# A change to a kernel

A Trainium2 kernel in raw Bass. Each change is traced through the code before it is run; then its result is given, and at the end why.

## The inputs

From the reference program:

~~~python
kernel_name = 'mk_early_fusion_embed_d1_tok_img768_r4_2223f8'
~~~

The reference program's inputs, by name, type and shape:

~~~text
x: float32 [32, 3, 84, 84]
x_txt: int32 [32, 128]
L0_tok_conv_w: float32 [192, 3, 16, 16]
L0_tok_conv_b: float32 [192]
L0_tok_pos_table: float32 [1024, 192]
L0_txt_turns: float32 [50257, 8]
L0_txt_poly_coeffs: float32 [8, 5, 192]
L0_txt_pos_table: float32 [512, 192]
L0_txt_ln_gamma: float32 [192]
L0_txt_ln_beta: float32 [192]
L0_attn_qkv_w: float32 [576, 192]
L0_attn_qkv_b: float32 [576]
L0_attn_proj_w: float32 [192, 192]
L0_attn_proj_b: float32 [192]
L0_ffn_Wg: float32 [3, 192]
L0_ffn_W1: float32 [3, 192, 768]
L0_ffn_b1: float32 [3, 768]
L0_ffn_W2: float32 [3, 768, 192]
L0_ffn_b2: float32 [3, 192]
~~~

## The kernel

This version passes the check below. Parts that the changes do not touch are left out, as marked.

~~~python
from contextlib import ExitStack
import numpy as np
import concourse.bass as bass
from concourse import mybir
ALU = mybir.AluOpType
ACT = mybir.ActivationFunctionType
F32 = mybir.dt.float32
BF16 = mybir.dt.bfloat16
I16 = mybir.dt.int16
I32 = mybir.dt.int32
AX = mybir.AxisListType.X
RMAX = bass.bass_isa.ReduceOp.max
P = 128
B, NI, NT = 32, 25, 128
N = NI + NT
# ... lines 16 to 22 left out
H, HD = 12, 16
HT = H // 4
RT = H + HT
# ... lines 26 to 28 left out
BIG = 3.0e38
# ... lines 30 to 34 left out
def ds(start, size):
    return bass.ds(start, size)
class Ctx:
    def __init__(self, nc, stack, dram):
        self.nc, self.stack, self.d = nc, stack, dram
    def sb(self, name, shape, dt=F32, stack=None):
        return (stack or self.stack).enter_context(self.nc.sbuf_tensor(name, shape, dt))
    def ps(self, name, shape, dt=F32, stack=None):
        return (stack or self.stack).enter_context(self.nc.psum_tensor(name, shape, dt))
    def sem(self, name):
        return self.stack.enter_context(self.nc.semaphore(name))
def embed(k, m):
    nc, d = k.nc, k.d
    Hres, xnT, ident = m["H"], m["xnT"], m["ident"]
    with ExitStack() as st:
        sb = lambda n, s, t=F32: k.sb(n, s, t, st)
# ... lines 51 to 62 left out
        in_img, in_small, in_ids = k.sem("in_img"), k.sem("in_small"), k.sem("in_ids")
        gathered = [k.sem(f"gathered{i}") for i in range(4)]
        iden = k.sem("iden")
        img_acc, img_out = k.sem("img_acc"), k.sem("img_out")
        pows, featT_ps, featT_sb, emb_acc, emb_out = (k.sem(x) for x in ("pows", "featT_ps", "featT_sb", "emb_acc", "emb_out"))
        lnv, lnroot, lnroot2, lnv2 = (k.sem(x) for x in ("lnv", "lnroot", "lnroot2", "lnv2"))
        st1, st2 = ([k.sem(f"{x}{y}") for y in ("stats", "aggr", "kept", "passed")] for x in "ab")
        xn_free, xn_done, xt_ps, xt_out = (k.sem(x) for x in ("xn_free", "xn_done", "xt_ps", "xt_out"))
        with nc.Block() as block:
            @block.sync
            def _(sp):
                sp.dma_start(ids[:, :], d["ids"]).then_inc(in_ids, 16)
                sp.dma_start(wimg[:, :, :], d["wimg"]).then_inc(in_img, 16)
                sp.dma_start(patches[:, :, :], d["patches"]).then_inc(in_img, 16)
                for t, n in ((posimg, "posimg"), (convb, "convb"), (postxt, "postxt"), (gamma, "gamma"), (beta, "beta"), (coef, "coef")):
                    sp.dma_start(t[:, :], d[n]).then_inc(in_small, 16)
            @block.gpsimd
            def _(pool):
                pool.memset(ident[:, :], 0.0).then_inc(iden, 1)
                pool.wait_ge(iden, 1)
                pool.affine_select(out=ident[:, :], in_=ident[:, :], compare_op=ALU.not_equal, fill=1.0,
                                   base=0, pattern=[[-1, P]], channel_multiplier=1).then_inc(iden, 1)
                pool.wait_ge(in_ids, 16)
                for b in range(B):
                    pool.indirect_dma_start(out=raw[:, b, :], out_offset=None, in_=d["turns"],
                                            in_offset=bass.IndirectOffsetOnAxis(ap=ids[:, b:b + 1], axis=0)
                                            ).then_inc(gathered[b // 8], 16)
            @block.tensor
            def _(pe):
                pe.sem_inc(featT_ps, 1)
                pe.sem_inc(xt_ps, 2)
# ... lines 94 to 126 left out
            def _(act):
                act.sem_inc(featT_sb, 1)
                act.sem_inc(xt_out, 4)
                with act.Fori(0, G) as g:
                    for u in range(2):
                        act.wait_ge(featT_ps, g * 2 + u + 2)
                        act.activation(featT[:, u, :], ptr[:, u, 0:P], ACT.Copy).then_inc(featT_sb, 1)
# ... lines 134 to 137 left out
                with act.Fori(0, G) as g:
                    act.wait_ge(xt_ps, g * 2 + 3)
                    for kt in range(2):
                        act.activation(
                            xnT[0:CK[kt], kt, ds(g * 4 * N, 4 * N)].rearrange("p (v n) -> p v n", n=N)[:, :, 0:NT],
                            ptr[0:CK[kt], kt, :].rearrange("p (v n) -> p v n", n=P), ACT.Copy).then_inc(xt_out, 1)
                    act.wait_ge(xt_ps, g * 2 + 4)
                    for kt in range(2):
                        act.activation(
                            xnT[0:CK[kt], kt, ds(g * 4 * N, 4 * N)].rearrange("p (v n) -> p v n", n=N)[:, :, NT:N],
                            pemb[0:CK[kt], kt, 0:P].rearrange("p (v n) -> p v n", n=32)[:, :, ID:32], ACT.Copy).then_inc(xt_out, 1)
            @block.vector
            def _(v):
                link = chained(v, k.sem("embed_chain"))
# ... lines 152 to 167 left out
                v.sem_inc(emb_out, 1)
                with v.Fori(0, G) as g:
                    for u in range(2):
                        v.wait_ge(featT_ps, g * 2 + u + 1)
                        v.tensor_copy(featT[:, 2 + u, :], feat[:, ds(g * 4 + 2 * u, 2), :].rearrange("p b f -> p (b f)")).then_inc(pows, 1)
                        v.wait_ge(emb_acc, g * 2 + u + 1)
                        v.tensor_tensor(Hres[:, ds(g * 4 + 2 * u, 2), :], pemb[:, :, 0:C], pos2, ALU.add).then_inc(emb_out, 1)
                v.wait_ge(emb_out, B // 2 + 1)
                norm_stats(v, Hres, stat, mv4, mv, B // 4, st1)
                def rsqrt(n, e, ready, rooted):
                    v.tensor_scalar(mv[:, 0:n, 1], mv[:, 0:n, 1], e, None, ALU.add).then_inc(ready, 1)
# ... lines 179 to 183 left out
                ln_a, ln_b = k.sem("ln_a"), k.sem("ln_b")
                with v.Fori(0, G) as g:
                    for w in range(4):
                        v.tensor_scalar(Hres[:, g * 4 + w, :], Hres[:, g * 4 + w, :], mv[:, g * 4 + w, 0:1],
                                        rstd[:, ds(g * 4 + w, 1)], ALU.subtract, ALU.mult).then_inc(ln_a, 1)
# ... lines 189 to 196 left out
                with v.Fori(0, G) as g:
# ... lines 198 to 202 left out
                    v.tensor_scalar(xn[:, 1, 0, :], Hres[:, g + B, :], mv[:, g + B, 0:1],
                                    rstd[:, ds(g + B, 1)], ALU.subtract, ALU.mult).then_inc(xn_done, 1)
def wait_apart(eng, sem, value, passed):
    eng.wait_ge(sem, value)
    eng.sem_inc(passed, 1)
def chained(eng, sem):
    seq = [0]
    def link(ins):
        seq[0] += 1
        ins.then_inc(sem, 1)
        eng.wait_ge(sem, seq[0])
# ... lines 214 to 221 left out
def quant_inputs(k, m):
    nc, d = k.nc, k.d
    xnT, ident, xqT, wqT = m["xnT"], m["ident"], m["xqT"], m["wqT"]
    with ExitStack() as st:
        sb = lambda n, s, t=F32: k.sb(n, s, t, st)
# ... lines 227 to 229 left out
        mm1, mm2 = sb("mm1", [P, 2]), sb("mm2", [P, 2])
# ... lines 231 to 236 left out
        in_w, chmm, lns, cs_raw, csd, csps, xr, xred, wready, wps, wcp, chain = (
            k.sem(x) for x in ("in_w", "chmm", "lns", "cs_raw", "csd", "csps", "xr", "xred", "wready", "wps", "wcp", "scale_chain"))
        with nc.Block() as block:
            @block.sync
            def _(sp):
                for t, n in ((wc, "wc"), (wp, "wp"), (wd, "wd")):
                    sp.dma_start(t[:, :, :], d[n]).then_inc(in_w, 16)
                sp.dma_start(m["biasp"][:, :], d["biasp"]).then_inc(in_w, 16)
                sp.dma_start(m["biasd"][:, :], d["biasd"]).then_inc(in_w, 16)
                sp.wait_ge(in_w, 80)
            @block.gpsimd
            def _(pool):
                pool.wait_ge(xr, 1)
                pool.partition_all_reduce(mm2[:, :], mm1[:, :], P, RMAX).then_inc(xred, 1)
            @block.scalar
            def _(act):
                act.wait_ge(chmm, 1)
                act.activation(lng[:, :], cs[:, :], ACT.Ln).then_inc(lns, 1)
                act.activation(lnw[:, :], wmax[:, :], ACT.Ln).then_inc(lns, 1)
                act.wait_ge(cs_raw, 1)
                act.activation(cs[:, :], lng[:, :], ACT.Exp).then_inc(lns, 1)
            @block.tensor
            def _(pe):
                pe.wait_ge(csd, 1)
                for kt in range(2):
                    mm = pe.matmul(pcs[:, kt * P:kt * P + CK[kt]], ones[:, :], diag[:, kt, 0:CK[kt]], start=True, stop=True)
                mm.then_inc(csps, 1)
                pe.wait_ge(wready, 1)
                for kt in range(2):
                    pe.wait_ge(wready, 1)
                    for t in range(8):
                        mm = pe.transpose(pw[:, kt, t * P:(t + 1) * P], wpb[:, t, kt * P:kt * P + P], identb[:, :])
                    mm.then_inc(wps, 1)
                pe.wait_ge(wcp, 2)
                for kt in range(2):
                    mm = pe.transpose(pw[:, kt, 0:P], wpb[:, 8, kt * P:kt * P + P], identb[:, :])
                mm.then_inc(wps, 1)
            @block.vector
            def _(v):
# ... lines 276 to 303 left out
                v.tensor_reduce(mm1[:, :], ext[:, :, :], AX, ALU.max).then_inc(xr, 1)
# ... lines 305 to 340 left out
def range_h(k, m):
    nc = k.nc
    xqT, wqT = m["xqT"], m["wqT"]
    NCH, W = 24, T // 24
    with ExitStack() as st:
        sb = lambda n, s, t=F32: k.sb(n, s, t, st)
        top, low = sb("top", [P, 5, NCH]), sb("low", [P, 5, NCH])
        hm, mm1, mm2 = sb("hm", [P, 2, 5]), sb("hm1", [P, 2]), sb("hm2", [P, 2])
        ph = k.ps("ph", [P, 2, 6, 256], F32, st)
        prod, seen, hr, hred, chain = (k.sem(x) for x in ("h_prod", "h_seen", "hr", "hred", "h_chain"))
        with nc.Block() as block:
            @block.tensor
            def _(pe):
                with pe.Fori(0, NCH // 2) as i:
                    for u in range(2):
                        pe.wait_ge(seen, i * 4 + 2 * u + 2)
                        for t in range(5):
                            for kt in range(2):
                                mm = pe.matmul(ph[:, u, t, 0:W], m["wdT"][:, kt, t * P:(t + 1) * P],
                                               xqT[:, kt, ds(i * (2 * W) + u * W, W)], start=(kt == 0), stop=(kt == 1))
                        mm.then_inc(prod, 1)
            @block.gpsimd
            def _(pool):
                pool.wait_ge(hr, 1)
                pool.partition_all_reduce(mm2[:, :], mm1[:, :], P, RMAX).then_inc(hred, 1)
            @block.vector
            def _(v):
                link = chained(v, chain)
                v.sem_inc(seen, 4)
                with v.Fori(0, NCH // 2) as i:
                    for u in range(2):
                        v.wait_ge(prod, i * 2 + u + 1)
                        v.tensor_reduce(top[:, :, ds(i * 2 + u, 1)], ph[:, u, 0:5, 0:W], AX, ALU.max).then_inc(seen, 1)
                        v.tensor_reduce(low[:, :, ds(i * 2 + u, 1)], ph[:, u, 0:5, 0:W], AX, ALU.min).then_inc(seen, 1)
                v.wait_ge(seen, 4 + 2 * NCH)
                link(v.tensor_reduce(hm[:, 0, :], top[:, :, :], AX, ALU.max))
                link(v.tensor_reduce(hm[:, 1, :], low[:, :, :], AX, ALU.min))
                link(v.tensor_tensor(hm[:, :, :], hm[:, :, :], m["ad"][:, :].unsqueeze(1).to_broadcast([P, 2, 5]), ALU.mult))
                link(v.tensor_tensor(hm[:, :, :], hm[:, :, :], m["biasd"][:, :].unsqueeze(1).to_broadcast([P, 2, 5]), ALU.add))
                link(v.tensor_reduce(mm1[:, 0:1], hm[:, 0, :], AX, ALU.max))
                v.tensor_reduce(mm1[:, 1:2], hm[:, 1, :], AX, ALU.min, negate=True).then_inc(hr, 1)
                v.wait_ge(hred, 1)
                quant_params(v, link, mm2, m["qh"])
                link(v.tensor_scalar(m["ap"][:, :], m["ap"][:, :], m["qh"][:, 1:2], None, ALU.mult))
                link(v.tensor_scalar(m["biasp"][:, :], m["biasp"][:, :], m["qh"][:, 1:2], None, ALU.mult))
def quant_qkv(k, m):
    nc, d = k.nc, k.d
    xqT, xqI, wqT, qk, vt, vi = (m[x] for x in ("xqT", "xqI", "wqT", "qk", "vt", "vi"))
    NCH, W = B // 2, 2 * N
    with ExitStack() as st:
        sb = lambda n, s, t=F32: k.sb(n, s, t, st)
# ... lines 392 to 395 left out
        q_prod, q_int, q_done, diag_ok, row_ps, v_prod, v_scaled, v_int, v_done, vrows, zeroed = (
            k.sem(x) for x in ("q_prod", "q_int", "q_done", "diag_ok", "row_ps", "v_prod", "v_scaled", "v_int", "v_done", "vrows", "v_zeroed"))
        with nc.Block() as block:
            @block.tensor
            def _(pe):
# ... lines 401 to 405 left out
                with pe.Fori(0, NCH) as i:
                    for u in range(2):
                        pe.wait_ge(q_int, i * 6 + 3 * u + 3)
                        for t in range(3):
                            for kt in range(2):
                                mm = pe.matmul(pq[:, u, t, 0:W], wqT[:, kt, (3 * u + t) * P:(3 * u + t + 1) * P],
                                               xqT[:, kt, ds(i * W, W)], start=(kt == 0), stop=(kt == 1))
# ... lines 413 to 418 left out
                with pe.Fori(0, B // 4) as i:
                    for u in range(2):
                        pe.wait_ge(v_scaled, i * 2 + u + 1)
                        for w in range(2):
                            mm = v_product(u, w, lambda kt: xqT[:, kt, ds(i * 4 * N + (2 * u + w) * N, NT)])
# ... lines 424 to 430 left out
            def _(act):
                with act.Fori(0, NCH) as i:
                    for u in range(2):
                        act.wait_ge(q_prod, i * 2 + u + 1)
                        act.wait_ge(q_done, i * 6 + 3 * u + 3)
                        for t in range(3):
                            j = 3 * u + t
                            act.activation(qi[:, u, t, :], pq[:, u, t, 0:W], ACT.Identity, scale=m["ap"][:, j:j + 1],
                                           bias=m["biasp"][:, j:j + 1]).then_inc(q_int, 1)
            @block.gpsimd
            def _(pool):
                pool.memset(vt[:, :, :], 0.0).then_inc(zeroed, 1)
                pool.memset(vi[:, :, :], 0.0).then_inc(zeroed, 1)
                pool.sem_inc(q_done, 6)
            @block.vector
            def _(v):
                link = chained(v, k.sem("v_chain"))
                v.sem_inc(q_int, 6)
                v.sem_inc(v_scaled, 2)
# ... lines 450 to 454 left out
                v.sem_inc(diag_ok, 1)
# ... lines 456 to 459 left out
                with v.Fori(0, NCH) as i:
                    for u in range(2):
                        for t in range(3):
                            v.wait_ge(q_int, i * 6 + 3 * u + t + 7)
                            v.tensor_scalar(qk[:, ds(i * 2, 2), 3 * u + t, :], qi[:, u, t, :].rearrange("p (b n) -> p b n", n=N), cap, None, ALU.min).then_inc(q_done, 1)
                v.wait_ge(zeroed, 2)
# ... lines 466 to 475 left out
                with v.Fori(0, B // 4) as i:
                    for u in range(2):
                        v_quant(u, i * 2 + u, vt[:, ds(i * 4 + 2 * u, 2), :])
                for u in range(G // 2):
                    v_quant(u % 2, B // 2 + u, vi[:, 2 * u:2 * u + 2, :])
                v.wait_ge(v_done, (B + G) // 2)
# ... lines 482 to 496 stand in the diff
    def load(self, sp, n, u):
        self.free(sp, n, u)
        for j in range(4):
            r = slice(32 * j, 32 * j + 32)
            sp.dma_start(self.kb[r, u, :, j, :], self.m["qk"][r, n, HT:2 * HT, :]).then_inc(self.loaded[u], 16)
            if not self.placing:
                sp.dma_start(self.qb[r, u, :, j, :], self.m["qk"][r, n, 0:HT, IW:N]).then_inc(self.loaded[u], 16)
    def place(self, pool, n, u):
        self.free(pool, n, u)
        for j in range(4):
            r = slice(32 * j, 32 * j + 32)
            ins = pool.tensor_copy(self.qb[r, u, :, j, :], self.m["qk"][r, n, 0:HT, IW:N])
        ins.then_inc(self.placed, 1)
    def ready(self, pe, n, half, u):
        pe.wait_ge(self.loaded[u], (half + 1) * (64 if self.placing else 128))
        if self.placing:
            pe.wait_ge(self.placed, n + 1)
    def scores_at(self, pe, n, u, i, bank):
        qk = self.m["qk"]
        for w in range(3):
            t, j = divmod(3 * i + w, 4)
            lhs, rhs = (qk[:, n, t, 0:NT], self.kb[:, u, t, j, :]) if t < HT else \
                (self.qb[:, u, w, :, :].rearrange("p j n -> p (j n)"), qk[:, n, HT + w, :])
            mm = pe.matmul(bank[:, w * N:(w + 1) * N], lhs, rhs, start=True, stop=True)
        mm.then_inc(self.scored, 1)
def range_scores(k, m):
# ... lines 523 to 549 stand in the diff
                    for u in range(2):
# ... lines 551 to 556 stand in the diff
                        dst = vbd.rearrange("p (g c) t j f -> p g c t j f", c=4)[32 * j:32 * j + 32, :, c, :, j, :]
                        src = m["vi"].rearrange("p g (t j f) -> p g t j f", j=4, f=32)[32 * c:32 * c + 32, :, :, j, :]
# ... lines 559 to 589 stand in the diff
                v.tensor_scalar(mm1[:, :], mm1[:, :], con[:, 0:1], None, ALU.mult).then_inc(sr, 1)
                v.wait_ge(sred, 1)
                quant_params(v, link, mm2, qa)
                inv = qa[:, 1:2]
                c = lambda i: con[:, i:i + 1]
                link(v.tensor_scalar(c(0), c(0), inv, None, ALU.mult))
                link(v.tensor_scalar(c(1), inv, 0.6931, 0.5, ALU.mult, ALU.add))
# ... lines 597 to 610 left out
                link(v.tensor_scalar(flat(rmax), flat(rmax), c(0), None, ALU.mult))
                link(v.tensor_scalar(flat(rmax), flat(rmax), ROUND, ROUND, ALU.add, ALU.subtract))
                link(v.tensor_scalar(flat(rmax), flat(rmax), qa[:, 3:4], None, ALU.min))
                link(v.tensor_scalar(c(0), c(0), -1.0, None, ALU.mult))
def attention(k, m):
    NB = RT // 3
    HALF = 8
# ... lines 618 to 624 stand in the diff
        oct_, pw = sb("octave", [P, RT, N], I16), sb("pow2", [P, RT, N], I16)
        ex, ph = sb("expo", [P, 2, RT, N]), sb("p_floor", [P, RT, N], I16)
        tot, inv, cap = sb("total", [P, RT]), sb("inv_total", [P, RT]), sb("top_weight", [P, RT])
        step = sb("octave_step", [P, P], BF16)
        pt, pi = sb("p_text", [P, RT, P], BF16), sb("p_image", [P, RT, 32], BF16)
        ptT, piT, pjT = sb("pT_text", [P, H, N], BF16), sb("pT_image", [P, HT, P], BF16), sb("pT_both", [P, HT, 32], BF16)
        vs = sb("v_stage", [P, 3 * P], BF16)
        banks, rem = k.ps("at_banks", [P, 3, 512], F32, st), k.ps("at_rem", [P, 2, 512], F32, st)
        pT, po = k.ps("at_pT", [P, 2, 1024], BF16, st), k.ps("at_out", [P, 512], F32, st)
        sem = lambda *names: (k.sem("at_" + y) for y in names)
        step_done, evicted, clipped, oct_done, pw_done, rem_done, sq_done = sem("step_done", "evicted", "clipped", "oct_done", "pw_done", "rem_done", "sq_done")
        e_done, tot_done, inv_done, hit_done, cap_done, w_done, ph_done, f_done = sem("e_done", "tot_done", "inv_done", "hit_done", "cap_done", "w_done", "ph_done", "f_done")
        pi_done, pt_done, pj_done, tr_done, ev_done, pv_done, out_done, vs_done = sem("pi_done", "pt_done", "pj_done", "tr_done", "ev_done", "pv_done", "out_done", "vs_done")
        def steps(eng, body):
            for kk in range(4):
                body(kk // 2, kk % 2)
            with eng.Fori(2, B // 2) as i:
                for kk in range(2):
                    body(i, kk)
            for kk in range(3):
                body(B // 2 + kk // 2, kk % 2)
        def batch(i, kk, lag):
            if isinstance(i, int) and not 0 <= i * 2 + kk - lag < B:
                return None
            return i * 2 + kk - lag, (kk - lag) % 2, i + (kk - lag) // 2
        def first(n, count):
            return isinstance(n, int) and n < count
# ... lines 652 to 658 stand in the diff
                    for u in range(2):
                        s.load(sp, i * 2 + u, u)
            @block.tensor
            def _(pe):
                pe.wait_ge(step_done, 1)
                def scores(n, u, half, which):
                    for b in which:
                        if b == 0:
                            s.ready(pe, n, half, u)
                        if not (first(n, 1) and b < 3):
                            pe.wait_ge(evicted, n * NB + ROOM[b])
                        s.scores_at(pe, n, u, b, banks[:, b % 3, :])
                def body(i, kk):
                    y = batch(i, kk, 3)
                    if y is not None:
                        n, u, _ = y
                        for b in range(NB):
# ... lines 676 to 678 left out
                            if not (first(n, 1) and b < 2):
                                pe.wait_ge(ev_done, n * NB + b - 1)
# ... lines 681 to 683 left out
                            if b == NB - 1:
                                for t in range(HT):
# ... lines 686 to 691 left out
                    if y is not None:
# ... lines 693 to 695 left out
                        for b in range(NB):
                            if not (first(n, 1) and b < 2):
                                pe.wait_ge(sq_done, n * NB + b - 1)
                            tiles = lambda a: a[:, 3 * b:3 * b + 3, :].rearrange("p w n -> p (w n)")
                            out = rem[:, (u + b) % 2, 0:3 * N]
                            pe.matmul(out, identb[:, :], tiles(below), start=True, stop=False)
                            pe.matmul(out, step[:, :], tiles(oct_).bitcast(BF16), start=False, stop=True).then_inc(rem_done, 1)
                    if now is not None:
                        scores(*now, range(3, NB))
                    y = batch(i, kk, 3)
                    if y is not None:
                        n, u, _ = y
                        pe.wait_ge(ev_done, n * NB + NB)
# ... lines 709 to 712 left out
                        for t in range(HT):
                            lhs = vbd[:, n, t, :, :].rearrange("p j f -> p (j f)")
                            pe.matmul(po[:, t * N:t * N + NT], lhs, piT[:, t, :], start=(t == 0), stop=False, skip_group_check=True)
                            pe.matmul(po[:, t * N + NT:(t + 1) * N], lhs, pjT[:, t, ID:32], start=False, stop=False, skip_group_check=True)
                            for j in range(4):
                                h = 4 * t + j
                                mm = pe.matmul(po[32 * j:32 * j + 32, t * N:(t + 1) * N], vs[:, h * 32:h * 32 + 32], ptT[:, h, :],
# ... lines 720 to 728 stand in the diff
                    y = batch(i, kk, 3)
                    if y is not None:
                        n, u, _ = y
                        if not first(n, 1):
                            act.wait_ge(pv_done, n)
                        act.activation(vs[:, :], vt[:, n, :], ACT.Copy).then_inc(vs_done, 1)
                        for b in range(NB):
                            act.wait_ge(tr_done, n * NB + b + 1)
                            slot = (u + b) % 2
                            if b < NB - 1:
                                act.activation(ptT[:, 3 * b:3 * b + 3, 0:NT], pT[:, slot, 0:3 * P].rearrange("p (j n) -> p j n", n=P), ACT.Copy).then_inc(ev_done, 1)
                            else:
                                act.activation(ptT[:, :, NT:N], pT[:, slot, 0:3 * P].rearrange("p (h n) -> p h n", n=32)[:, :, ID:32], ACT.Copy)
                                act.activation(piT[:, :, :], pT[:, slot, 3 * P:6 * P].rearrange("p (j n) -> p j n", n=P), ACT.Copy).then_inc(ev_done, 1)
                    y = batch(i, kk, 1)
                    if y is not None:
# ... lines 745 to 748 left out
                        for b in range(NB):
                            act.wait_ge(rem_done, n * NB + b + 1)
# ... lines 751 to 753 left out
                    if y is not None:
# ... lines 755 to 757 left out
                        for b in range(NB):
                            act.wait_ge(s.scored, n * NB + b + 1)
                            for w in range(3):
                                t = 3 * b + w
                                ins = act.activation(dist[:, t, :], banks[:, b % 3, w * N:(w + 1) * N], ACT.Relu,
                                                     scale=c(0), bias=rmax[:, n, t:t + 1])
                            ins.then_inc(evicted, 1)
                    y = batch(i, kk, 3)
                    if y is not None:
                        n, u, _ = y
                        act.wait_ge(pv_done, n + 1)
                        act.activation(out_f32(m)[:, n, :], po[:, 0:HT * N], ACT.Copy, scale=P_UNIT).then_inc(out_done, 1)
                steps(act, body)
            @block.vector
            def _(v):
                v.tensor_scalar(step[:, :], identb[:, :], c(1), -2.0 ** 118, ALU.mult, ALU.mult).then_inc(step_done, 1)
                halves = (slice(0, HALF), slice(HALF, RT))
                def body(i, kk):
# ... lines 776 to 778 left out
                    if yb is not None:
                        nb, ub, _ = yb
                        e = ex[:, ub]
                        v.wait_ge(sq_done, nb * NB + NB)
                        v.wait_ge(pw_done, nb + 1)
                        for t in range(RT):
                            ins = v.scalar_tensor_tensor(e[:, t, :], e[:, t, :], c(7), pw[:, t, :].bitcast(BF16),
                                                         ALU.add, ALU.mult, accum_out=tot[:, t:t + 1])
                        ins.then_inc(e_done, 1)
                    if yf is not None:
                        v.wait_ge(evicted, nf * NB + NB)
                        if not first(nf, 1):
                            v.wait_ge(rem_done, nf * NB)
# ... lines 792 to 804 left out
                    if yb is not None:
# ... lines 806 to 810 left out
                        flat = lambda a, r: a[:, r, :].rearrange("p w n -> p (w n)")
                        v.wait_ge(cap_done, nb + 1)
                        for half in halves:
                            for t in range(half.start, half.stop):
                                ins = v.tensor_scalar(e[:, t, :], e[:, t, :], inv[:, t:t + 1], cap[:, t:t + 1], ALU.mult, ALU.min)
                            ins.then_inc(w_done, 1)
                        for h, half in enumerate(halves):
                            v.wait_ge(w_done, nb * 2 + h + 1)
                            v.tensor_scalar(flat(ph, half), high(half), 1.5 * 2.0 ** 30, 1.5 * 2.0 ** 30 - 128.0 * 109, ALU.add, ALU.subtract).then_inc(ph_done, 1)
                        for h, half in enumerate(halves):
                            v.wait_ge(ph_done, nb * 2 + h + 1)
                            v.scalar_tensor_tensor(flat(e, half), flat(ph, half).bitcast(BF16), 0.75, flat(e, half), ALU.add, ALU.mult).then_inc(f_done, 1)
                        if not first(nb, 1):
                            v.wait_ge(tr_done, nb * NB)
                        for h, half in enumerate(halves):
                            bits = e[:, half, :].bitcast(I16).rearrange("p w (n two) -> p w n two", two=2)[:, :, :, 1]
                            v.wait_ge(f_done, nb * 2 + h + 1)
                            v.tensor_scalar(pi[:, half, :].bitcast(I16), bits[:, :, IW:N], -128, None, ALU.bitwise_and).then_inc(pi_done, 1)
                            v.tensor_scalar(pt[:, half, :].bitcast(I16), bits[:, :, 0:NT], -128, None, ALU.bitwise_and).then_inc(pt_done, 1)
# ... lines 830 to 832 left out
                        v.transpose(pjT[:, :, :].rearrange("p t n -> p (t n)"), pi[:, H:RT, :].rearrange("p t n -> p (t n)")).then_inc(pj_done, 1)
# ... lines 834 to 836 left out
def project(k, m):
    Hres, ident, identb, qh, qo, qp = (m[x] for x in ("H", "ident", "identb", "qh", "qo", "qp"))
    CH = B // 2
    with ExitStack() as st:
        sb = lambda n, s, t=F32: k.sb(n, s, t, st)
# ... lines 842 to 849 left out
        pw, pr, py = k.ps("pj_pw", [P, 1024], BF16, st), k.ps("pj_pr", [P, 512], F32, st), k.ps("pj_py", [P, 4, 512], F32, st)
        loaded, wready, wps, wdone, rps, red, redd, oq, y_acc, y_mul, y_out = (
            k.sem("pj_" + x) for x in ("loaded", "wready", "wps", "wdone", "rps", "red", "redd", "oq", "y_acc", "y_mul", "y_out"))
        real = out_f32(m)
        with k.nc.Block() as block:
            @block.sync
            def _(sp):
                sp.dma_start(wraw[:, :, :], k.d["wproj"]).then_inc(loaded, 16)
                sp.dma_start(brow[:, :], k.d["projb"]).then_inc(loaded, 16)
                sp.dma_start(pad[:, :], k.d["pad"]).then_inc(loaded, 16)
            @block.gpsimd
            def _(pool):
                for i in range(2):
                    pool.wait_ge(red, i + 1)
                    pool.partition_all_reduce(mm[2 * i + 1][:, :], mm[2 * i][:, :], P, RMAX).then_inc(redd, 1)
# ... lines 865 to 893 left out
            def _(v):
                link = chained(v, k.sem("pj_chain"))
# ... lines 896 to 904 left out
                flat = m["qkflat"].bitcast(F32)
# ... lines 906 to 910 left out
                v.tensor_copy(wT[:, :, :].rearrange("p t n -> p (t n)"), pw[:, 0:HT * 2 * P]).then_inc(wdone, 1)
# ... lines 912 to 916 left out
                o_int = k.sem("pj_o_int")
                v.sem_inc(oq, 1)
                with v.Fori(0, CH // 2) as i:
                    for u in range(2):
# ... lines 921 to 923 left out
                        v.tensor_scalar(o16[:, u, :, :], real[:, ds(b2, 2), :], inv[:, 0:1], qo[:, 3:4], ALU.mult, ALU.min).then_inc(o_int, 1)
                        v.wait_ge(o_int, n + 1)
                        v.tensor_copy(oT[:, :, ds(b2, 2), :].rearrange("p t b n -> p b t n"), o16[:, u, :, :].rearrange("p b (t n) -> p b t n", t=HT)).then_inc(oq, 1)
# ... lines 927 to 930 left out
                v.sem_inc(y_mul, 2)
# ... lines 932 to 943 left out
                flat = lambda a: a[:, :, :].rearrange("p t c -> p (t c)")
                link(v.tensor_reduce(mm[2][:, 0:1], flat(Y), AX, ALU.max))
                link(v.tensor_reduce(mm[2][:, 1:2], flat(Y), AX, ALU.min, negate=True))
                v.sem_inc(red, 1)
# ... lines 948 to 952 left out
def norm_stats(v, rows, stat, mv4, mv, groups, sem):
    stats, aggr, kept, passed = sem
    v.sem_inc(kept, 1)
    with v.Fori(0, groups) as g:
        wait_apart(v, kept, g + 1, passed)
# ... lines 958 to 963 left out
        v.tensor_copy(mv[:, ds(g * 4, 4), :], mv4[:, :, :]).then_inc(kept, 1)
    v.wait_ge(kept, groups + 1)
def ffn_inputs(k, m):
    d, Hres, ident = k.d, m["H"], m["ident"]
    xh, xl, w1h, w1l, w2h, w2l, sel, gw, gwi = (m[x] for x in ("xh", "xl", "w1h", "w1l", "w2h", "w2l", "sel", "gw", "gwi"))
    with ExitStack() as st:
        sb = lambda n, s, t=F32: k.sb(n, s, t, st)
# ... lines 971 to 977 left out
        loaded, var, rooted, xn_done, xt_ps, xt_hi, xt_out, zeroed, gready, gps, eready, edone = (
            k.sem("f_" + x) for x in ("loaded", "var", "rooted", "xn_done", "xt_ps", "xt_hi", "xt_out", "zeroed", "gready", "gps", "eready", "edone"))
        w_hi, st_sems = k.sem("f_w_hi"), [k.sem("f_st" + x) for x in ("stats", "aggr", "kept", "passed")]
# ... lines 981 to 985 left out
        with k.nc.Block() as block:
            @block.sync
            def _(sp):
                sp.dma_start(w1[:, :, :, :], d["w1"]).then_inc(loaded, 16)
                sp.dma_start(w2[:, :, :, :], d["w2"]).then_inc(loaded, 16)
                sp.dma_start(wg[:, :, :], d["wg"]).then_inc(loaded, 16)
                sp.dma_start(m["b2"][:, :, :], d["b2"]).then_inc(loaded, 16)
                sp.dma_start(m["b2c"][:, :, :], d["b2c"]).then_inc(loaded, 16)
            @block.gpsimd
            def _(pool):
                pool.memset(xh[64:P, 1, :], 0.0).then_inc(zeroed, 1)
                pool.memset(xl[64:P, 1, :], 0.0).then_inc(zeroed, 1)
                pool.wait_ge(zeroed, 2)
                pool.memset(xh[64:65, 1, :], 1.0).then_inc(zeroed, 1)
            @block.tensor
            def _(pe):
                pe.sem_inc(xt_ps, 2)
                with pe.Fori(0, G) as g:
                    pe.wait_ge(xn_done, g * 2 + 1)
                    pe.wait_ge(xt_out, g * 4 + 2)
                    for kt in range(2):
                        for w in range(4):
                            mm = pe.transpose(ptx[0:CK[kt], kt, w * P:(w + 1) * P], xn[:, 0, w, kt * P:kt * P + CK[kt]], ident[:, :])
                    mm.then_inc(xt_ps, 1)
                    pe.wait_ge(xn_done, g * 2 + 2)
                    pe.wait_ge(xt_out, g * 4 + 4)
                    for kt in range(2):
                        mm = pe.transpose(pim[0:CK[kt], kt, 0:P], xn[:, 1, 0, kt * P:kt * P + CK[kt]], ident[:, :])
                    mm.then_inc(xt_ps, 1)
                pe.wait_ge(gready, 1)
                for kt in range(2):
                    mm = pe.matmul(pg[:, 0:E * B], ones[:, :], gp[:, kt, :, :].rearrange("p e b -> p (e b)"), start=(kt == 0), stop=(kt == 1))
                mm.then_inc(gps, 1)
            @block.scalar
            def _(act):
                act.wait_ge(var, 1)
                act.activation(root[:, :], mv[:, :, 1], ACT.Sqrt).then_inc(rooted, 1)
                act.wait_ge(loaded, 80)
                act.activation(w1h[:, :, :, :], w1[:, :, :, :], ACT.Copy).then_inc(w_hi, 1)
                act.activation(w2h[:, :, :, :], w2[:, :, :, :], ACT.Copy).then_inc(w_hi, 1)
                with act.Fori(0, G) as g:
                    for i, (cols, ps) in enumerate(halves):
                        act.wait_ge(xt_ps, g * 2 + i + 3)
                        for kt in range(2):
                            act.activation(cols(xh, kt, g), ps(kt), ACT.Copy).then_inc(xt_hi, 1)
                act.wait_ge(eready, 1)
                act.activation(lg[:, :, :], lg[:, :, :], ACT.Exp).then_inc(edone, 1)
            @block.vector
            def _(v):
                link = chained(v, k.sem("f_chain"))
# ... lines 1036 to 1040 left out
                v.sem_inc(xt_out, 4)
                with v.Fori(0, G) as g:
# ... lines 1043 to 1047 left out
                    v.tensor_scalar(xn[:, 1, 0, :], Hres[:, g + B, :], mv[:, g + B, 0:1],
                                    rstd[:, ds(g + B, 1)], ALU.subtract, ALU.mult).then_inc(xn_done, 1)
# ... lines 1050 to 1056 left out
                v.wait_ge(zeroed, 3)
# ... lines 1058 to 1090 left out
def experts(k, m):
    out, Hres = k.d["out"], m["H"]
    xh, xl, w1h, w1l, w2h, w2l, sel, gw, gwi, b2 = (m[x] for x in ("xh", "xl", "w1h", "w1l", "w2h", "w2l", "sel", "gw", "gwi", "b2"))
    with ExitStack() as st:
        sb = lambda n, s, t=F32: k.sb(n, s, t, st)
# ... lines 1096 to 1099 left out
        h_acc, h_act, g_hi, g_split, y_acc, y_bias, y_out, i_bias, i_rows, i_out, image_out = (
            k.sem("e_" + x) for x in ("h_acc", "h_act", "g_hi", "g_split", "y_acc", "y_bias", "y_out", "i_bias", "i_rows", "i_out", "image_out"))
        g_room, passed = k.sem("e_g_room"), k.sem("e_passed")
        sent = [k.sem(f"e_sent{j}") for j in range(4)]
# ... lines 1104 to 1116 left out
        with k.nc.Block() as block:
            @block.sync
            def _(sp):
                def body(c, kk):
                    y = batch(c, kk, 0)
                    if y is not None:
                        n, j, u, grp = y
                        wait_apart(sp, y_out, n + 2, passed)
                        sp.dma_start(out[n, NI:N, :], ot[:, j, :]).then_inc(sent[j], 16)
                        if j == 3:
                            wait_apart(sp, i_out, grp + 2, passed)
                            for q in range(4):
                                sp.dma_start(out[grp * 4 + q, 0:NI, :], oi[32 * q + ID:32 * q + 32, :]).then_inc(image_out, 16)
                with sp.Fori(0, G) as i:
                    for kk in range(4):
                        body(i, kk)
                for q in range(4):
                    sp.wait_ge(sent[q], 16 * G + 16)
                sp.wait_ge(image_out, 64 * G + 64)
            @block.tensor
            def _(pe):
                def body(c, kk):
# ... lines 1139 to 1160 left out
                    if y is not None:
                        n, j, u, grp = y
                        e = pe.value_load(sel[0:1, ds(n, 1)], min_val=0, max_val=E - 1)
# ... lines 1164 to 1173 left out
                steps(pe, body)
            @block.scalar
            def _(act):
                act.sem_inc(h_act, 4)
                with act.Fori(0, B // 2) as i:
                    for u in range(2):
                        n = i * 2 + u
                        act.wait_ge(g_room, n + 1)
                        for b in range(2):
                            act.wait_ge(h_acc, n * 2 + b + 1)
                            act.activation(g[:, u, 3 * b:3 * b + 3, :].rearrange("p f n -> p (f n)"), p1[:, u, b, 0:3 * N], ACT.Gelu).then_inc(h_act, 1)
            @block.vector
            def _(v):
                v.sem_inc(g_room, 2)
                v.sem_inc(y_bias, 2)
                v.sem_inc(i_out, 1)
                v.sem_inc(i_rows, 1)
                v.sem_inc(y_out, 1)
                v.sem_inc(image_out, 64)
                for q in range(4):
                    v.sem_inc(sent[q], 16)
                def body(c, kk):
                    y = batch(c, kk, 0)
                    if y is not None:
                        n, j, u, grp = y
                        v.wait_ge(h_act, n * 2 + 6)
                        if not (isinstance(c, int) and n < 2):
# ... lines 1201 to 1205 left out
                        v.sem_inc(g_room, 1)
                    y = batch(c, kk, 1)
                    if y is not None:
                        n, j, u, grp = y
                        e = v.value_load(sel[0:1, ds(n, 1)], min_val=0, max_val=E - 1)
# ... lines 1211 to 1214 left out
                        for kt in range(2):
                            ins = v.tensor_scalar(yT[0:CK[kt], kt, 32 * j:32 * j + 32], p2[0:CK[kt], u, C + 32 * kt:C + 32 * kt + 32],
                                                  b2c[0:CK[kt], kt, ds(e, 1)], None, ALU.add)
# ... lines 1218 to 1220 left out
                        v.scalar_tensor_tensor(ot[:, j, :], yb[:, u, :], gw[:, ds(n, 1)], Hres[:, n, :], ALU.mult, ALU.add).then_inc(y_out, 1)
                    y = batch(c, kk, 2)
                    if y is not None and y[1] == 3:
# ... lines 1224 to 1226 left out
                        v.scalar_tensor_tensor(oi[:, :], p3[:, 0:C], gwi[:, ds(grp, 1)], Hres[:, B + grp, :], ALU.mult, ALU.add).then_inc(i_out, 1)
                steps(v, body)
def build(nc, d):
    with ExitStack() as stack:
# ... lines 1231 to 1241 left out
        att2 = ExitStack()
        m["rmax"] = k.sb("rmax", [P, B, RT], F32, att2)
        m["vt"], m["vi"] = k.sb("vt", [P, B, 3 * P], BF16, att2), k.sb("vi", [P, G, 3 * P], BF16, att2)
        mid = ExitStack()
        with mid:
            m["xqT"], m["wqT"] = k.sb("xqT", [P, 2, T], BF16, mid), k.sb("wqT", [P, 2, 9 * P], BF16, mid)
            m["xqI"] = k.sb("xqI", [P, 2, G * P], BF16, mid)
            m["wdT"] = k.sb("wdT", [P, 2, 5 * P], BF16, mid)
            m["xnT"] = m["qkflat"][:, 0:4 * T].bitcast(F32).rearrange("p (t n) -> p t n", t=2)
            embed(k, m)
            quant_inputs(k, m)
            range_h(k, m)
# ... lines 1254 to 1259 stand in the diff
            project(k, m)
        m["xh"], m["xl"] = k.sb("xh", [P, 2, T], BF16), k.sb("xl", [P, 2, T], BF16)
        m["w1h"], m["w1l"] = k.sb("w1h", [P, 2, E, FF], BF16), k.sb("w1l", [P, 2, E, FF], BF16)
        m["w2h"], m["w2l"] = k.sb("w2h", [P, E, FT, C], BF16), k.sb("w2l", [P, E, FT, C], BF16)
        m["sel"], m["gw"], m["gwi"], m["b2"], m["b2c"] = k.sb("sel", [P, B], I32), k.sb("gw", [P, B]), k.sb("gwi", [P, G]), k.sb("b2", [P, E, C]), k.sb("b2c", [P, 2, E])
        ffn_inputs(k, m)
        experts(k, m)
def layout(i):
# ... lines 1268 to 1286 left out
    qw, qb = f["L0_attn_qkv_w"], f["L0_attn_qkv_b"]
# ... lines 1288 to 1291 left out
    wp[:, :HD], bp[:, :HD] = qw.reshape(3 * H, HD, C), qb.reshape(3 * H, HD)
    r["wp"], r["biasp"] = wp.reshape(9, P, C).transpose(1, 0, 2), bp.reshape(9, P).T
    dense = [slice(i, i + P) for i in (0, 128, 256, 384, 448)]
    r["wd"], r["biasd"] = np.stack([qw[i] for i in dense], 1), np.stack([qb[i] for i in dense], 1)
# ... lines 1296 to 1299 left out
    r["pad"] = np.repeat(np.where(np.arange(P) % 32 < HD, BIG, -BIG).astype(np.float32)[:, None], 2, 1)
# ... lines 1301 to 1323 left out
~~~

## The check

Each version is built for the chip and then run in the instruction-level simulator with its race detector on. The run must end, and the outputs must be finite and agree with the reference within bounds. A version can fail by a data race, a semaphore race, a deadlock, NaN or inf, wrong values, a read of memory that it has not written, or a refusal by the build. The simulator fills memory that was never written with NaN and refuses most reads of bytes that still belong to an earlier tile.

## Change 1, to the kernel above

~~~diff
--- before.py
+++ after.py
@@ -482,15 +482,11 @@
                 for j in range(4):
                     v.memset(vi[32 * j:32 * j + ID, :, :], 0.0)
 class Stage:
-    def __init__(self, k, sb, m, name, placing):
+    def __init__(self, k, m, name, placing):
         self.m, self.placing = m, placing
-        self.kb, self.qb = sb(name + "_kb", [P, 2, HT, 4, N], BF16), sb(name + "_qb", [P, 2, HT, 4, 32], BF16)
+        self.kb, self.qb = m["kb"], m["qb"]
         self.loaded = [k.sem(f"{name}_loaded{i}") for i in range(2)]
-        self.placed, self.zeroed, self.scored = k.sem(name + "_placed"), k.sem(name + "_zeroed"), k.sem(name + "_scored")
-    def clear(self, pool):
-        pool.memset(self.kb[:, :, :, :, :], 0.0).then_inc(self.zeroed, 1)
-        pool.memset(self.qb[:, :, :, :, :], 0.0).then_inc(self.zeroed, 1)
-        pool.wait_ge(self.zeroed, 2)
+        self.placed, self.scored = k.sem(name + "_placed"), k.sem(name + "_scored")
     def free(self, eng, n, u):
         if not (isinstance(n, int) and n < 2):
             eng.wait_ge(self.scored, (n - 1) * (RT // 3))
@@ -523,27 +519,34 @@
     NB = RT // 3
     with ExitStack() as st:
         sb = lambda n, s, t=F32: k.sb(n, s, t, st)
-        s = Stage(k, sb, m, "rs", True)
-        low = sb("score_low", [P, B, RT])
+        s = Stage(k, m, "rs", True)
+        low, copy, spent = sb("score_low", [P, B]), sb("score_copy", [P, 2, RT, N]), sb("score_spent", [P, RT * N], BF16)
         rmax, con = m["rmax"], m["con"]
         mm1, mm2 = sb("sm1", [P, 2]), sb("sm2", [P, 2])
         banks = k.ps("rs_banks", [P, NB, 512], F32, st)
-        reduced, bank_used, sr, sred, vbd_zero = (k.sem(x) for x in ("rs_reduced", "rs_bank_used", "rs_r", "rs_red", "vbd_zero"))
+        cleared, kept, topped, lowered, sr, sred, vbd_zero = (
+            k.sem(x) for x in ("rs_cleared", "rs_kept", "rs_topped", "rs_lowered", "rs_r", "rs_red", "vbd_zero"))
         vbd = m["vbd"]
+        def pairs(eng, body):
+            for u in range(2):
+                body(u, u)
+            with eng.Fori(1, B // 2) as i:
+                for u in range(2):
+                    body(i * 2 + u, u)
+        def early(n, count):
+            return isinstance(n, int) and n < count
         with k.nc.Block() as block:
             @block.gpsimd
             def _(pool):
-                s.clear(pool)
-                s.place(pool, 0, 0)
-                s.place(pool, 1, 1)
-                with pool.Fori(1, B // 2) as i:
-                    for u in range(2):
-                        s.place(pool, i * 2 + u, u)
+                pool.memset(m["qb"][:, :, :, :, :], 0.0).then_inc(cleared, 1)
+                pool.memset(m["kb"][:, 1, :, :, :], 0.0).then_inc(cleared, 1)
+                pool.wait_ge(cleared, 3)
+                pairs(pool, lambda n, u: s.place(pool, n, u))
                 pool.wait_ge(sr, 1)
                 pool.partition_all_reduce(mm2[:, :], mm1[:, :], P, RMAX).then_inc(sred, 1)
             @block.sync
             def _(sp):
-                sp.wait_ge(s.zeroed, 2)
+                sp.wait_ge(cleared, 3)
                 s.load(sp, 0, 0)
                 s.load(sp, 1, 1)
                 with sp.Fori(1, B // 2) as i:
@@ -551,6 +554,14 @@
                         s.load(sp, i * 2 + u, u)
             @block.scalar
             def _(act):
+                def body(n, u):
+                    for b in range(NB):
+                        act.wait_ge(s.scored, n * NB + b + 1)
+                        if b == 0 and not early(n, 2):
+                            act.wait_ge(topped, n - 1)
+                            act.wait_ge(lowered, n - 1)
+                        act.activation(copy[:, u, 3 * b:3 * b + 3, :].rearrange("p w n -> p (w n)"), banks[:, b, 0:3 * N], ACT.Copy).then_inc(kept, 1)
+                pairs(act, body)
                 act.wait_ge(vbd_zero, 1)
                 for c in range(4):
                     for j in range(4):
@@ -559,31 +570,34 @@
                         act.activation(dst, src, ACT.Copy)
             @block.tensor
             def _(pe):
-                with pe.Fori(0, B // 2) as i:
-                    for u in range(2):
-                        n = i * 2 + u
-                        s.ready(pe, n, i, u)
-                        for b in range(NB):
-                            pe.wait_ge(bank_used, n * NB + b + 1)
-                            s.scores_at(pe, n, u, b, banks[:, b, :])
+                def body(n, half, u):
+                    s.ready(pe, n, half, u)
+                    for b in range(NB):
+                        if not early(n, 1):
+                            pe.wait_ge(kept, (n - 1) * NB + b + 1)
+                        s.scores_at(pe, n, u, b, banks[:, b, :])
+                for u in range(2):
+                    body(u, 0, u)
+                with pe.Fori(1, B // 2) as i:
+                    for u in range(2):
+                        body(i * 2 + u, i, u)
             @block.vector
             def _(v):
                 link = chained(v, k.sem("rs_chain"))
-                v.sem_inc(bank_used, NB)
+                v.memset(m["kb"][:, 0, :, :, :], 0.0).then_inc(cleared, 1)
                 v.memset(vbd[:, :, :, :, :], 0.0).then_inc(vbd_zero, 1)
                 with v.Fori(0, B // 2) as i:
                     for u in range(2):
                         n = i * 2 + u
-                        for b in range(NB):
-                            tiles = banks[:, b, 0:3 * N].rearrange("p (w n) -> p w n", n=N)
-                            v.wait_ge(s.scored, n * NB + b + 1)
-                            v.tensor_reduce(rmax[:, n, 3 * b:3 * b + 3], tiles, AX, ALU.max).then_inc(reduced, 1)
-                            v.tensor_reduce(low[:, n, 3 * b:3 * b + 3], tiles, AX, ALU.min).then_inc(bank_used, 1)
-                v.wait_ge(reduced, B * NB)
-                v.wait_ge(bank_used, (B + 1) * NB)
+                        v.wait_ge(kept, n * NB + NB)
+                        v.tensor_reduce(rmax[:, n, :], copy[:, u, :, :], AX, ALU.max).then_inc(topped, 1)
+                        v.tensor_scalar(spent[:, :], copy[:, u, :, :].rearrange("p t n -> p (t n)"), 1.0, BIG, ALU.mult, ALU.min,
+                                        accum_out=low[:, ds(n, 1)]).then_inc(lowered, 1)
+                v.wait_ge(topped, B)
+                v.wait_ge(lowered, B)
                 flat = lambda x: x[:, :, :].rearrange("p b t -> p (b t)")
                 link(v.tensor_reduce(mm1[:, 0:1], flat(rmax), AX, ALU.max))
-                link(v.tensor_reduce(mm1[:, 1:2], flat(low), AX, ALU.min, negate=True))
+                link(v.tensor_reduce(mm1[:, 1:2], low[:, :], AX, ALU.min, negate=True))
                 qh, qa = m["qh"], m["qa"]
                 link(v.tensor_tensor(con[:, 0:1], qh[:, 0:1], qh[:, 0:1], ALU.mult))
                 link(v.tensor_scalar(con[:, 0:1], con[:, 0:1], HD ** -0.5, None, ALU.mult))
@@ -618,7 +632,7 @@
     ROOM = (-1, 0, -2, 1, 2)
     with ExitStack() as st:
         sb = lambda n, s, t=F32: k.sb(n, s, t, st)
-        s = Stage(k, sb, m, "at", False)
+        s = Stage(k, m, "at", False)
         qk, vt, vbd, con, rmax, identb = (m[x] for x in ("qk", "vt", "vbd", "con", "rmax", "identb"))
         c = lambda i: con[:, i:i + 1]
         dist, below = sb("distance", [P, RT, N], I16), sb("below", [P, RT, N], BF16)
@@ -652,7 +666,6 @@
         with k.nc.Block() as block:
             @block.sync
             def _(sp):
-                sp.wait_ge(s.zeroed, 2)
                 s.load(sp, 0, 0)
                 s.load(sp, 1, 1)
                 with sp.Fori(1, B // 2) as i:
@@ -720,9 +733,6 @@
                                                start=False, stop=(h == H - 1), skip_group_check=True)
                         mm.then_inc(pv_done, 1)
                 steps(pe, body)
-            @block.gpsimd
-            def _(pool):
-                s.clear(pool)
             @block.scalar
             def _(act):
                 def body(i, kk):
@@ -1254,6 +1264,7 @@
             quant_qkv(k, m)
         with att:
             m["vbd"] = k.sb("vbd", [P, B, HT, 4, 32], BF16, att2)
+            m["kb"], m["qb"] = k.sb("kb", [P, 2, HT, 4, N], BF16, att2), k.sb("qb", [P, 2, HT, 4, 32], BF16, att2)
             range_scores(k, m)
             attention(k, m)
             att2.close()
~~~

### Trace

1. The diff, in order.
 - `Stage`: `kb`/`qb` come from `m`; `clear` and `zeroed` are removed.
 - `range_scores` buffers: `low` shrinks to `[P, B]`. `copy` `[P, 2, RT, N]` fp32 and `spent` `[P, RT*N]` bf16 are new. Four semaphores replace `reduced` and `bank_used`.
 - Pool and sync: Pool clears `qb` and `kb[:, 1]`; both queues wait `cleared` 3.
 - ACT: copies each bank into `copy`.
 - PE: waits `kept` instead of `bank_used`.
 - DVE: clears `kb[:, 0]`, then reduces from `copy`, the minimum through `accum_out`.
 - `attention`: no clear, and no `zeroed` wait on sync.
 - `build`: allocates `kb`, `qb` on `att2`.

2. Clearing. Who writes all of `kb` and `qb` before the first load? Pool issues two memsets, each with `.then_inc(cleared, 1)`, and DVE issues `v.memset(m["kb"][:, 0, ...]).then_inc(cleared, 1)`. The total is 3, and nothing else increments `cleared`. `pool.wait_ge(cleared, 3)` and `sp.wait_ge(cleared, 3)` therefore need all three. DVE's memset has no wait before it, so there is no cycle. PE reaches `kb` only after `loaded` 64, and `qb` only after `placed`; both follow the clear.

3. Stage slots. `free` returns for integers 0 and 1; for n = 2 it waits `scored` >= (2-1)*5 = 5, the end of batch 0, and for n = 31 it waits 150, the end of batch 29. Slot u is n mod 2, so the last reader of that slot has finished. `ready` asks (half+1)*64: half 0 gives 64, half 15 gives 1024. Each load adds 4*16 = 64, and the next load on a slot starts only after PE consumed the last, so a partial count cannot mix two loads. `placed` reaches n+1 per batch.

4. PE and the banks. For n = 0 there is no wait. For n = 1, bank 0 waits `kept` >= 1 and bank 4 waits 5; for n = 31, bank 4 waits 30*5+5 = 155. ACT increments `kept` in bank order, five per batch, so 155 means that bank 4 of batch 30 has been copied. ACT in turn waits `scored` >= n*5+b+1. Could PE and ACT meet in one bank? ACT reads bank b only after its third matmul, and PE returns to b only after that copy. Each output is 3*153*4 = 1836 bytes, inside a 2 KiB bank. DVE no longer reads these banks at all, so no bank collision pair remains.

5. `copy` slots. ACT at n = 2 waits `topped` >= 1 and `lowered` >= 1, meaning DVE has finished batch 0 in slot 0; at n = 31 both waits are 30, meaning batch 29. The wait stands at b == 0, before all five writes. DVE waits `kept` >= n*5+5: 5 at n = 0, 160 at n = 31, and ACT makes 32*5 = 160. The five writes cover columns 0..14 of `RT` = 15, so the reductions read only written elements. The chain PE → ACT → DVE has two slots free at the start, so it cannot close into a cycle.

6. `spent` is single. Does batch n+1's write collide with batch n's? `kept` for batch n+1 implies `lowered` only up to batch n-1, so no semaphore orders these two writes. Both come from DVE, `spent` is never read, and a `tensor_reduce` stands between them. The Trainium skill (VectorE page) says that the DVE is strict FIFO and that the next op does not start until the pipe empties; its warning concerns a read after a write. A write after a write on one engine, with no reader, stays in order. The residue is whether the race detector counts it as an unordered pair.

7. The minimum. `tensor_scalar(..., 1.0, BIG, ALU.mult, ALU.min, accum_out=low[:, ds(n, 1)])`: is the accumulation a minimum? The elementwise result is x. If op1 drives the accumulator, `low[:, n]` is the row minimum, as before but over 15*153 = 2295 elements together. If it always summed, `mm1[:, 1:2]` would be a negated sum and the quantiser range would be wrong. The passing `scalar_tensor_tensor` with `ALU.add, ALU.mult` fills `tot`, a different instruction form. The Trainium skill does not say which operation folds. The operands chosen, a neutral 1.0 and a neutral BIG with min, fit only the op1 reading. The bf16 output is scratch; `low` is fp32, and the skill describes the ALU as fp32 inside. This stays as a residual risk.

8. Tail. `v.wait_ge(topped, B)` and `v.wait_ge(lowered, B)` ask 32 each, and 32 increments of each occur. Every column of `rmax` and `low` is then written, and the linked reductions read them. Taking the minimum of per-batch minima equals the earlier minimum over `[B, RT]`.

9. ACT's later work. `act.wait_ge(vbd_zero, 1)` now follows the bank loop; DVE signals it before its own loop, so nothing blocks. The new ACT operands, fp32 PSUM in and fp32 SBUF out, are legal. Pool touches SBUF only.

10. `attention` without the clear. Loads there write only blocks `[32j..., u, :, j, :]` of both buffers, the same blocks that `load` and `place` wrote before. Off-diagonal blocks keep their zeros from step 2, since nothing printed writes them. The first loads overwrite diagonal blocks last read by PE in the earlier `nc.Block()`; PE's final scores are upstream of `kept` 160 and of DVE's finish, and the two blocks run in sequence. Removing `s.clear` also removes the only producer of `zeroed`, and its printed waits go with it. The new `Stage` has its own `at_` semaphores from zero.

11. Space. `copy` is 2*15*153*4 = 18360 bytes and `spent` 4590. `kb` and `qb`, 7344 + 1536, stay live in both phases, as `attention` already carried its own pair. `attention` holds `ex` at 18360 plus five 4590-byte tiles and more beside the same outer tensors, so `range_scores` stays below that peak. Four semaphores go and four arrive.

12. Forecast. Counts, slots and zeros close. The riskiest new access is DVE reading `copy[:, u]`, closed by `v.wait_ge(kept, n * NB + NB)` against ACT's waits on `topped` and `lowered`. Two unproved points remain: the accumulator's fold (wrong values) and `spent`'s rewrite (a race report). Neither shows as a failure in the printed lines, so the version is expected to pass.

Verdict before the run: it passes the check (chance of passing: 73 in 100).

### Result

The version failed with a data race.

~~~text
RaceCondition: Single-core race (core 0)
WRITE(score_spent) without proper synchronization with prior op WRITE(score_spent) which is DVE instruction #600, but this WRITE is only synchronized with DVE instructions through #597.
Prior Instruction I-2022 : DVE TensorScalarPtr out=[dt.bfloat16@score_spent_set:[[2295, 128], [1, 2295]], dt.float32@score_low_set:R[DVE_tmp_2020][[32, 128], [1, 1]]] in=[dt.float32@score_copy_set:[[4590, 128], [1, 2295]], 1, 300000000000000000000000000000000000000] op0=AluOpType.mult reverse0=False op1=AluOpType.min reverse1=False apply_transpose=False is_tensor_scalar_addr=False is_scalar_tensor_tensor=False is_tensor_tensor_scan=False negate_second_output=False  update:S[rs_lowered]++1
Current Instruction I-2041 : DVE TensorScalarPtr out=[dt.bfloat16@score_spent_set:[[2295, 128], [1, 2295]], dt.float32@score_low_set:R[DVE_tmp_2039][[32, 128], [1, 1]]] in=[dt.float32@score_copy_set+2295:[[4590, 128], [1, 2295]], 1, 300000000000000000000000000000000000000] op0=AluOpType.mult reverse0=False op1=AluOpType.min reverse1=False apply_transpose=False is_tensor_scalar_addr=False is_scalar_tensor_tensor=False is_tensor_tensor_scan=False negate_second_output=False  update:S[rs_lowered]++1
~~~

## Trying a fix

Step 6 named this fault as its residue. I-2022 is batch 0's `tensor_scalar` (DVE #600), I-2041 batch 1's; both write all 2295 columns of `score_spent`, synchronized only through #597. The repair makes the next write wait for `lowered`, the increment that I-2022 carries.

~~~diff
--- before.py
+++ after.py
@@ -594,4 +594,5 @@
                         v.tensor_scalar(spent[:, :], copy[:, u, :, :].rearrange("p t n -> p (t n)"), 1.0, BIG, ALU.mult, ALU.min,
                                         accum_out=low[:, ds(n, 1)]).then_inc(lowered, 1)
+                        v.wait_ge(lowered, n + 1)
                 v.wait_ge(topped, B)
                 v.wait_ge(lowered, B)
~~~

After batch n exactly n+1 increments of `lowered` exist, so the new wait can always be met, and every later write of `spent` follows the previous one. No space is added, and ACT's waits keep their counts. The remaining risk is one that the race may have hidden: step 7's fold of `accum_out`, which would show as wrong values if it were not a minimum. That leaves a pass likely but not certain. Chance of passing: 84 in 100.

The patched version passed the check.

The run confirms that the added `v.wait_ge(lowered, n + 1)` cures the race, and no second fault appeared; the patched version was not run on a chip. The change's copy and `accum_out` path stay. The wait stands before the next trip's `tensor_reduce` too, so that reduction can no longer overlap the write of `spent`. The later `v.wait_ge(lowered, B)` now adds nothing. The printed code shows no other place to mend.

## Why change 1 failed

The checker's report shows the rule: a DVE write over an earlier DVE write needs a wait or an explicit drain, and queue order does not count. Before the change there was no `spent`; each trip's reductions wrote their own columns of `rmax` and `low`, so nothing was overwritten.

Nothing reads `spent`, so whichever write lands last, no output changes: on this pair only the checker objects.

The trace in hindsight. Step 6 went wrong in its conclusion. It found the exact pair, then argued it into order from FIFO issue and from "the next op does not start until the pipe empties". The VectorE page calls that a start-to-start gap, "not a data-visibility fence", and adds that an op which is not held starts earlier. The strict FIFO that step 6 credits to that page is stated on the TensorE page, and it orders the queue, not the landing of two writes. The step left open the one question that decided the run: whether the race detector counts the pair as unordered.

The printed code pointed the other way: in `ffn_inputs` Pool runs `pool.wait_ge(zeroed, 2)` between its own memset of `xh[64:P, 1, :]` and its memset of `xh[64:65, 1, :]`, a write over a write on one engine with no read between them. Step 12 then listed the race report as an unproved point but forecast a pass. Its sentence that neither point shows as a failure in the printed lines is wrong for `spent`: step 6 had found from those lines that no semaphore orders the two writes.

The slot, bank and semaphore counts of steps 2 to 5 recount correctly. The `accum_out` fold that step 7 doubted stands unchanged in the patched version, which met the value check in the simulator.

To carry over. When a change adds a scratch tile written on every loop trip, look for a semaphore path from each write to the next write of the same bytes, even on one engine and even if nothing reads the tile. A wait that reaches back two batches covers two slots, not one.
